# A change to a kernel

A Trainium2 kernel in raw Bass. Each change is traced through the code before it is run; then its result is given, and at the end why.

## The inputs

From the reference program:

~~~python
kernel_name = 'mk_prb_d2_jaxref_r4_43e25d'
~~~

The reference program's inputs, by name, type and shape:

~~~text
L0_attn_x: float32 [2, 2048, 256]
L0_attn_norm1_w: float32 [256]
L0_attn_W_in: float32 [256, 1064]
L0_attn_conv_w: float32 [544, 3]
L0_attn_conv_b: float32 [544]
L0_attn_dt_bias: float32 [8]
L0_attn_A_log: float32 [8]
L0_attn_D: float32 [8]
L0_attn_norm_gate_w: float32 [512]
L0_attn_W_out: float32 [512, 256]
L0_attn_norm2_w: float32 [256]
L0_attn_mlp_w1: float32 [256, 1024]
L0_attn_mlp_b1: float32 [1024]
L0_attn_mlp_w2: float32 [1024, 256]
L0_attn_mlp_b2: float32 [256]
L0_ffn_Wq: float32 [256, 256]
L0_ffn_routers: float32 [255, 256]
L0_ffn_leaf_keys: float32 [256, 256]
L0_ffn_leaf_values: float32 [256, 256]
L0_ffn_Wout_w: float32 [256, 256]
L0_ffn_Wout_b: float32 [256]
L1_attn_in_proj_w: float32 [1156, 256]
L1_attn_conv_w: float32 [640, 1, 4]
L1_attn_conv_b: float32 [640]
L1_attn_dt_bias: float32 [4]
L1_attn_A_log: float32 [4]
L1_attn_D_param: float32 [4]
L1_attn_norm_w: float32 [512]
L1_attn_out_proj_w: float32 [256, 512]
L1_ffn_Wr: float32 [256, 8]
L1_ffn_W1: float32 [8, 256, 1024]
L1_ffn_b1: float32 [8, 1024]
L1_ffn_W2: float32 [8, 1024, 256]
L1_ffn_b2: float32 [8, 256]
~~~

## The kernel

This version passes the check below. Parts that the changes do not touch are left out, as marked.

~~~python
import concourse.bass as bass
from concourse import mybir
from contextlib import ExitStack
P = 128
D = 256
KD = D // P
DI = 512
T = 512
CH = 4
NB, SEQ = 2, 2048
NT = NB * SEQ
STEPS = NT // T
# ... lines 13 to 19 left out
BUNCH = 16
# ... lines 21 to 37 left out
    def __init__(self, sem, per, base=0):
        self.sem, self.per, self.base = sem, per, base
    def wait_ge(self, eng, step, n):
        value = step * self.per + n
        if isinstance(value, int) and value <= 0:
            return
        eng.wait_ge(self.sem, value + self.base if self.base else value)
def counted(signal, per):
    return Signal(signal.sem, per, signal.base + STEPS * signal.per)
class Chain:
    def __init__(self, sem, per, base=0):
# ... lines 49 to 56 left out
    def put(self, ins):
        self.n += 1
        ins.then_inc(self.links.sem, 1)
# ... lines 60 to 65 left out
        self.name, self.taps, self.state, self.heads, self.cpart = name, taps, state, heads, cpart
        self.hp = DI // heads
# ... lines 68 to 87 left out
def program(nc, d, out):
    ctx = ExitStack()
    with ctx:
        def sb(name, shape, dt=fp32):
            return ctx.enter_context(nc.sbuf_tensor(name, shape, dt))
        def under(name, shape, dt, skip=0):
            with ExitStack() as room:
                if skip:
                    room.enter_context(nc.sbuf_tensor(name + "_skip", [P, skip], fp32))
                return room.enter_context(nc.sbuf_tensor(name, shape, dt))
        def sem(name):
            return ctx.enter_context(nc.semaphore(name))
# ... lines 100 to 108 left out
        W = []
        for L in LAYERS:
# ... lines 111 to 172 left out
        CC = sb("Ct", [P, T])
        Ct, C2 = CC[0:64, :], CC[64:P, :]
# ... lines 175 to 177 left out
        SS = sb("S", [P, DI])
        S1 = SS[:, 0:2 * P]
# ... lines 180 to 186 left out
        XD = sb("XD", [P, 2, DI])
        Bs = sb("Bs", [P, 2, 64])
        yb = sb("yb", [P, 2, DI])
# ... lines 190 to 200 left out
        UB, CB = (u, am[:, 0:5, :]), (Ct, am[0:64, 5, :])
# ... lines 202 to 207 left out
        DG = (tt[:, 0, :], tt[:, 1, :])
# ... lines 209 to 240 left out
        OL = sb("OL", [P, 2, BUNCH, P], bf16)
# ... lines 242 to 259 left out
        bank = [ctx.enter_context(nc.psum_tensor(f"bank{k}", [P, 512], fp32)) for k in range(8)]
# ... lines 261 to 300 left out
        for L in LAYERS[0:1]:
# ... lines 302 to 340 left out
        s0, s1, n = sets[0], Signals(), "m1_"
        s1.f_full = [sig(n + f"front_full{k}", len(LAYERS[1].front) // 2) for k in range(2)]
        s1.head_full = [sem(n + f"head_full{k}") for k in range(2)]
        s1.hT_loaded = [sig(n + f"hT_loaded{q}", 8) for q in range(2)]
        s1.x_loaded = [sig(n + f"x_loaded{q}", 8) for q in range(2)]
        s1.dA_stored, s1.thr_stored, s1.thr_loaded = (sig(n + name, 16) for name in (
            "decays_stored", "threshold_stored", "threshold_loaded"))
        s1.dA_loaded = [sig(n + f"decays_loaded{half}", 16) for half in range(2)]
        s1.e_in, s1.e_out, s1.a, s1.cum_full, s1.ex, s1.w_end, s1.dA, s1.dAT_full = (counted(x, 1) for x in (
            s0.e_in, s0.e_out, s0.a, s0.cum_full, s0.ex, s0.w_end, s0.r, s0.v))
        s1.sct_full, s1.sct, s1.thr = (sig(n + name) for name in (
            "scoresT_full", "scoresT_ready", "threshold_ready"))
        s1.dAT = counted(s0.hT, 2)
        s1.xb, s1.halo, s1.u, s1.xc = (counted(x, per) for x, per in ((s0.xb, 10), (s0.halo, 5), (s0.u, 5), (s0.xc, 6)))
        s1.yo_full = counted(s0.yo_full, 2 * CH)
# ... lines 356 to 359 left out
        s1.xd, s1.dg = counted(s0.xd, CH), sig(n + "dt_diagonals", CH)
        s1.halos = sig(n + "halos_cleared")
        s1.half = sig(n + "inter_half", CH)
        s1.E, s1.M, s1.rv = (sig(n + name, CH) for name in ("decays", "mask_ready", "y_var"))
# ... lines 364 to 419 left out
        def front_use(L, name):
            if name in L.head:
                n = L.head.index(name)
                return 2 + n % 2, n // 2
            n = L.front.index(name)
            return n % 2, n // 2
# ... lines 426 to 428 left out
        def front_wait(eng, L, s, i, name):
            k, m = front_use(L, name)
            s.f_full[k].wait_ge(eng, i, m + 1)
            return bank[k]
# ... lines 433 to 437 left out
        def front1(eng, kind, n):
            first = 1 if n == 0 else 2 * n
            later = 2 * n + (3 if n + 1 < TILES1 else 2)
            k, count = {"z": (0, first), "xt": (1, first), "inter": (0, later), "state": (1, later)}[kind]
            s1.f_full[k].wait_ge(eng, 0, count if n >= 0 else 0)
            return bank[k]
# ... lines 444 to 455 left out
        def open_front(pe, L, s, i, name):
            uses = L.head if name in L.head else L.front
            n = uses.index(name)
            before, step = (uses[n - 2], i) if n >= 2 else (uses[n - 2], i - 1)
            signal, count = front_reader(s, before)
            signal.wait_ge(pe, step, count)
            return bank[front_use(L, name)[0]]
# ... lines 463 to 469 left out
        def filled(ins, s, L, name):
            ins.then_inc(s.f_full[front_use(L, name)[0]].sem, 1)
        def back_filled(ins, name):
            ins.then_inc(b_full[back_use(name)[0]].sem, 1)
# ... lines 474 to 483 left out
        def _(sp):
# ... lines 485 to 608 left out
            def load_decays(i, half):
                s1.E.wait_ge(sp, i - 1, 2 * half + 2)
                sp.dma_start(dAB[half], dA_d[2 * i + half].partition_broadcast(P)).then_inc(s1.dA_loaded[half].sem, 16)
# ... lines 612 to 655 left out
        def _(pool):
# ... lines 657 to 676 left out
            def xrows(L, s, i, c):
                nh, hp, q = L.heads, L.hp, c % 2
                s.xsb.wait_ge(pool, i, c + 1)
                s.w_end.wait_ge(pool, i, 1)
                if c >= 2:
                    front_wait(pool, L, s, i, f"state{c-2}")
                else:
                    front_wait(pool, L, s, i - 1, f"state{c+2}")
# ... lines 685 to 784 left out
            def xrows1(i, c):
# ... lines 786 to 791 left out
                g.tensor_tensor(Xs[:, q, :].rearrange("p (h e) -> p h e", h=NH1), x3,
                                WEND[:, hd].unsqueeze(2).to_broadcast([P, NH1, P]), ALU.mult).then_inc(s1.xs.sem, 1)
# ... lines 794 to 856 left out
        def _(act):
# ... lines 858 to 864 left out
            def raw(L, s, i, j):
                blk = (j - 1) % 5
                p = front_wait(act, L, s, i, L.blocks[j])
                if j == 0:
                    front_wait(act, L, s, i - L.lag, "xt3")
# ... lines 870 to 874 left out
                a.activation(xbuf[:, blk, L.halo:L.halo + T], p[:, :], ACT.Copy).then_inc(s.xb.sem, 1)
# ... lines 876 to 884 left out
            def second_c(L, s, i):
                n, cp = L.state, L.cpart
                s.t1.wait_ge(act, i, 0)
                a.activation(C2[0:n, :], s.u_buf[cp:cp + n, 4, :], ACT.Silu).then_inc(s.c2.sem, 1)
# ... lines 889 to 895 left out
            def rows_turned(L, s, i):
                for k in range(KD):
                    p = front_wait(act, L, s, i, f"hT{k}")
                    front_wait(act, L, s, i - 1, "z3")
                    a.activation(s.hT_buf[:, k, :], p[:, :], ACT.Copy).then_inc(s.hT.sem, 1)
            def gates(L, s, i):
                leaf_sig.wait_ge(act, i, 0)
                gs_sig.wait_ge(act, i, 2)
                for k in range(2):
                    p = front_wait(act, L, s, i, f"gate{k}")
# ... lines 906 to 908 left out
            def chunk(L, s, i, c):
                q = c % 2
                p = front_wait(act, L, s, i, f"z{c}")
                s.yg.wait_ge(act, i, c - 1)
                a.activation(zs[:, q, :], p[:, :], ACT.Silu).then_inc(s.zs.sem, 1)
                p = front_wait(act, L, s, i, f"xt{c}")
                s.xdt.wait_ge(act, i, c - 1)
                s.xd.wait_ge(act, i, c - 1)
                a.activation(Xsb[:, q, :], p[:, :], ACT.Copy).then_inc(s.xsb.sem, 1)
            def square(L, s, i, c):
# ... lines 919 to 922 left out
                a.activation(junk[:, :], yb[:, c % 2, :], ACT.Square,
                             accum_out=ssq[:, c:c + 1]).then_inc(s.ssq.sem, 1)
            def transposed(L, s, i, c):
                s.yo_full.wait_ge(act, i, 2 * c + 1)
                a.activation(yT[:, :, :], YO[:, :].rearrange("p (k t) -> p k t", k=CH),
                             ACT.Copy).then_inc(s.yT.sem, 1)
# ... lines 929 to 939 left out
            def up_weights_high():
                act.wait_ge(w_up, 16 * W_UP)
                for k in range(KD):
                    for half in range(2):
                        a.activation(W1H[k][half], w1[:, k, half * HID // 2:(half + 1) * HID // 2], ACT.Copy,
                                     scale=n2w[:, k:k + 1]).then_inc(up_high, 1)
            def raw1(i, j):
                blk, n = (j - 1) % 5, 5 * i + j
                p = bank[(2 if i else 0) + n % 2]
                act.wait_ge(s1.head_full[n % 2], n // 2 + 1)
                if n == 0:
                    s0.g_full.wait_ge(act, STEPS - 1, CH)
                    s0.c2.wait_ge(act, STEPS - 1, 1)
                    s0.halo.wait_ge(act, STEPS - 1, 5)
                if j == 0:
                    front1(act, "xt", CH * (i - 1) - 1)
                    front1(act, "inter", CH * (i - 1) - 1)
                    s1.g_full.wait_ge(act, i - 2, CH)
                ub, w = UB[i % 2], W[1]["conv"]
                a.activation(ub[:, blk, :], p[:, :], ACT.Identity, bias=w[:, blk, 4:5],
                             scale=w[:, blk, 3:4]).then_inc(s1.xb.sem, 1)
                s1.halo.wait_ge(act, i - 1, j + 1)
                a.activation(xbuf[:, blk, 3:3 + T], p[:, :], ACT.Copy).then_inc(s1.xb.sem, 1)
            def silu1(i, j):
                blk = (j - 1) % 5
                ub, cb = UB[i % 2], CB[i % 2]
                s1.u.wait_ge(act, i, j + 1)
                if i == 0 and j == 0:
                    s0.t1.wait_ge(act, STEPS - 1, CH)
                if j == 0:
                    a.activation(cb[0:64, :], ub[64:P, 4, :], ACT.Silu).then_inc(s1.xc.sem, 1)
                    s1.xc.wait_ge(act, i, 1)
                    a.activation(ub[:, 4, :], ub[:, 4, :], ACT.Silu).then_inc(s1.xc.sem, 1)
                else:
                    a.activation(ub[:, blk, :], ub[:, blk, :], ACT.Silu).then_inc(s1.xc.sem, 1)
            def chunk1(i, c):
                q, n = c % 2, CH * i + c
                p = front1(act, "z", n)
# ... lines 978 to 982 left out
                p = front1(act, "xt", n)
                s1.xs.wait_ge(act, i, c - 1)
                s1.y0.wait_ge(act, i, c - 1)
                a.activation(Xsb[:, q, :], p[:, :], ACT.Copy).then_inc(s1.xsb.sem, 1)
                s1.xsb.wait_ge(act, i, c + 1)
                for k in range(NH1):
                    ins = a.activation(XD[:, q, P * k:P * (k + 1)], Xsb[:, q, P * k:P * (k + 1)], ACT.Copy,
                                       scale=W[1]["D"][:, k:k + 1])
                ins.then_inc(s1.xd.sem, 1)
            def step0(f, b, n):
                L, s = LAYERS[0], sets[0]
                def lT_copies():
                    for k in range(KD):
                        p = back_wait(act, b, f"lT{k}")
                        back_wait(act, b - 1, "down3")
                        a.activation(lT[:, k, :], p[:, :], ACT.Copy).then_inc(lT_sig.sem, 1)
                def h2T_copies():
                    for k in range(KD):
                        p = back_wait(act, b, f"h2T{k}")
                        back_wait(act, b - 1, "up7")
                        a.activation(h2Th[:, k, :], p[:, :], ACT.Copy).then_inc(h2T_sig.sem, 1)
# ... lines 1004 to 1058 left out
                if b is not None:
                    for k in range(2):
# ... lines 1061 to 1063 left out
                        a.activation(nT[:, :, 2 * P * k:2 * P * (k + 1)],
                                     p[:, :].rearrange("p (k n) -> p k n", k=KD), ACT.Copy).then_inc(nT_sig.sem, 1)
# ... lines 1066 to 1076 left out
            raw(LAYERS[0], sets[0], 0, 1)
            step0(0, None, 1)
            act.wait_ge(w_rest, 16 * W_REST)
            a.activation(W[1]["A"][:, :], W[1]["A"][:, :], ACT.Exp).then_inc(a_exp, 1)
            step0(1, 0, 2)
            with act.Fori(2, STEPS - 1) as i:
                step0(i, i - 1, i + 1)
            step0(STEPS - 1, STEPS - 2, None)
            step0(None, STEPS - 1, None)
            act.drain().then_inc(phase, 1)
            act.wait_ge(phase, 5)
            def dt_diagonals(n):
                s1.E.wait_ge(act, 0, n - 1)
                for k in range(NH1):
                    ins = a.activation(DG[n % 2][:, P * k:P * (k + 1)], ident[:, :], ACT.Copy,
                                       scale=DT[:, NH1 * n + k:NH1 * n + k + 1])
# ... lines 1093 to 1103 stand in the diff
                s1.yg.wait_ge(act, i, c + 1)
                s1.ssq.wait_ge(act, i, c)
                a.activation(junk[:, :], yb[:, c % 2, :], ACT.Square,
                             accum_out=ssq[:, c:c + 1]).then_inc(s1.ssq.sem, 1)
            def transposed1(i, c):
                s1.yo_full.wait_ge(act, i, 2 * c + 1)
                a.activation(yT[:, :, :], YO2[c % 2][:, :].rearrange("p (k t) -> p k t", k=CH),
                             ACT.Copy).then_inc(s1.yT.sem, 1)
            def high_w1(e, m):
                w1_loaded.wait_ge(act, e, 16)
                up_full.wait_ge(act, 2 * e - 1, 2 * m + 2)
                sl = slice(2 * m * P, 2 * (m + 1) * P)
                a.activation(w1h[:, :, sl], ws1[:, :, sl], ACT.Copy).then_inc(w1_high.sem, 1)
            def high_w2(e, m):
                w2_loaded.wait_ge(act, e, 16)
                down_full.wait_ge(act, 2 * e - 1, 2 * m + 2)
                sl = slice(2 * m, 2 * (m + 1))
                a.activation(w2h[:, sl, :], ws2[:, sl, :], ACT.Copy).then_inc(w2_high.sem, 1)
            def high_tokens(u):
                up_full.wait_ge(act, u - 1, HB)
                for k in range(KD):
                    xt_full.wait_ge(act, u, k + 1)
                    a.activation(xTh[:, k, :], bank[k][:, :], ACT.Copy).then_inc(xt_high.sem, 1)
# ... lines 1127 to 1133 left out
            a.activation(dAT[:, 1:P], INTRA[:, 1:P], ACT.Copy).then_inc(s1.dAT.sem, 1)
            dt_diagonals(0)
            dt_diagonals(1)
            for n in range(TILES1):
# ... lines 1138 to 1164 left out
                elif n == 3:
                    eb_loaded.wait_ge(act, 0, 32)
                    bias_steps.wait_ge(act, 0, 2)
                    a.activation(b2s[0:NE, :, :], b2f[:, :].unsqueeze(1).to_broadcast([NE, 2, D]),
                                 ACT.Copy).then_inc(bias_steps.sem, 1)
# ... lines 1170 to 1173 left out
            def hidden(u, j):
                up_full.wait_ge(act, u, j + 1)
                am_low.wait_ge(act, u, j - 1)
                a.activation(am2[:, j % 2, :], bank[j % 2][:, :], ACT.Gelu,
# ... lines 1178 to 1181 left out
                a.activation(amh[:, j % 4, :], am2[:, j % 2, :], ACT.Copy).then_inc(am_high.sem, 1)
# ... lines 1183 to 1206 left out
        def _(dve):
# ... lines 1208 to 1235 left out
            def fused_weights():
# ... lines 1237 to 1245 left out
                v.tensor_copy(ID0.rearrange("p (h t) -> p h t", h=4),
                              ident[:, :].unsqueeze(1).to_broadcast([P, 4, P])).then_inc(own, 1)
# ... lines 1248 to 1254 left out
            def up_weights_low(k):
                nonlocal count
                dve.wait_ge(up_high, 2 * KD)
                for half in range(2):
                    v.scalar_tensor_tensor(out=W1L[k][half], in0=w1[:, k, half * HID // 2:(half + 1) * HID // 2],
                                           scalar=n2w[:, k:k + 1], in1=W1H[k][half], op0=ALU.mult,
# ... lines 1261 to 1283 left out
            def dt_raw(L, s, i):
                n, nh = CH * L.heads, L.heads
                s.a.wait_ge(dve, i, 0)
                p = front_wait(dve, L, s, i, "dt")
                v.tensor_tensor(dts[:, 0, 0:n].rearrange("p (c h) -> p c h", c=CH),
                                p[:, 0:n].rearrange("p (c h) -> p c h", c=CH),
                                W[LAYERS.index(L)]["dtb"][:, :].unsqueeze(1).to_broadcast([P, CH, nh]),
# ... lines 1291 to 1295 left out
            def conv(L, s, i, j, ch):
# ... lines 1297 to 1299 left out
                for k in range(L.taps - 1):
                    if k:
                        ch.see(dve)
                    ins = v.scalar_tensor_tensor(out=s.u_buf[:, blk, :], in0=xbuf[:, blk, k:k + T],
                                                 scalar=w[:, blk, k:k + 1], in1=s.u_buf[:, blk, :], op0=ALU.mult,
                                                 op1=ALU.add)
                    if k < L.taps - 2:
                        ch.put(ins)
                    else:
                        ins.then_inc(s.u.sem, 1)
# ... lines 1310 to 1322 left out
            def softplus(L, s, i, ch):
                n, w = CH * L.heads, W[LAYERS.index(L)]
                x, _, ratio, square, series, positive, log_decay = (dts[:, k, 0:n] for k in range(7))
                def op(ins):
                    ch.put(ins)
# ... lines 1328 to 1340 left out
                op(v.tensor_tensor(log_decay.rearrange("p (c h) -> p c h", c=CH),
                                   s.dtv_buf[:, 0, 0:n].rearrange("p (c h) -> p c h", c=CH),
                                   w["A"][:, :].unsqueeze(1).to_broadcast([P, CH, L.heads]), ALU.mult))
                v.tensor_scalar(s.dtv_buf[:, 1, 0:n], log_decay, LIM, None, ALU.max).then_inc(s.a.sem, 1)
            def start(L, s, i, ch):
# ... lines 1346 to 1350 left out
                for half in range(2):
                    rows = slice(64 * half, 64 * (half + 1))
                    ch.put(v.tensor_copy(exs[rows, :].rearrange("p (c h) -> p c h", c=CH),
                                         s.ex_buf[rows, 2, 0:n].rearrange("p (c h) -> p c h", c=CH)
                                         [:, :, 4 * half:4 * half + 4]))
                ch.see(dve)
                s.S.wait_ge(dve, i, 0)
                v.tensor_scalar(S1, S1, flags[:, bass.ds(i, 1)], None, ALU.mult).then_inc(s.S.sem, 1)
            def layer_norm(L, s, i, between=None):
# ... lines 1360 to 1366 left out
                front_wait(dve, L, s, i - 1, "hT1")
# ... lines 1368 to 1382 left out
            def chunk(L, s, i, c, ch):
                q, nh, hp = c % 2, L.heads, L.hp
                s.g_full.wait_ge(dve, i, c + 1)
                if c >= 2:
                    front_wait(dve, L, s, i, f"state{c-2}")
                else:
                    front_wait(dve, L, s, i - 1, f"state{c+2}")
                v.tensor_copy(Bs[:, q, 0:L.state], BTP0[q][:, 0:L.state]).then_inc(s.bs.sem, 1)
                s.xsb.wait_ge(dve, i, c + 1)
                v.tensor_tensor(Xdt[:, q, :].rearrange("p (h e) -> p h e", h=nh),
                                Xsb[:, q, :].rearrange("p (h e) -> p h e", h=nh),
                                s.dtv_buf[:, 0, c * nh:(c + 1) * nh].unsqueeze(2).to_broadcast([P, nh, hp]),
                                ALU.mult).then_inc(s.xdt.sem, 1)
                for j in range(L.segs):
                    s.E.wait_ge(dve, i, c * L.segs + j + 1)
                    e3 = E0[c][:, 512 * j:512 * (j + 1)].rearrange("p (h t) -> p h t", h=4)
                    v.tensor_tensor(e3, e3, GP0[q].unsqueeze(1).to_broadcast([P, 4, P]), ALU.mult).then_inc(s.M.sem, 1)
            def scans(L, s, i, c):
                s.dA_loaded[c].wait_ge(dve, i, 16)
                for j in range(L.segs):
                    e = E0[c][:, 512 * j:512 * (j + 1)]
                    v.tensor_tensor_scan(e, e, ID0, 0.0, ALU.mult, ALU.add).then_inc(s.E.sem, 1)
# ... lines 1405 to 1421 stand in the diff
                                       ALU.mult))
                s.t1.wait_ge(dve, i, c + 1)
                s.xd.wait_ge(dve, i, c + 1)
                ch.put(v.tensor_tensor(yb[:, q, :], yb[:, q, :], XD[:, q, :], ALU.add))
                ch.see(dve)
                s.intra_full.wait_ge(dve, i, c + 1)
                v.tensor_tensor(yb[:, q, :], yb[:, q, :], INTRA[:, :], ALU.add).then_inc(s.y0.sem, 1)
                p = front_wait(dve, L, s, i, f"state{c}")
                v.tensor_tensor(S1, S1, p[:, 0:2 * P], ALU.add).then_inc(s.S.sem, 1)
                s.zs.wait_ge(dve, i, c + 1)
                s.y0.wait_ge(dve, i, c + 1)
                v.tensor_tensor(yb[:, q, :], yb[:, q, :], zs[:, q, :], ALU.mult).then_inc(s.yg.sem, 1)
            def mixed0(s, i, c):
                s.yo_full.wait_ge(dve, i, 2 * c + 2)
                s.ry.wait_ge(dve, i, c + 1)
                if c == 0:
# ... lines 1438 to 1442 left out
            def op(ins):
                dve1.put(ins)
                dve1.see(dve)
            def conv1(i, j):
                blk, ub, w = (j - 1) % 5, UB[i % 2], W[1]["conv"]
                s1.xb.wait_ge(dve, i, 2 * (j + 1))
                for k in range(3):
                    ins = v.scalar_tensor_tensor(out=ub[:, blk, :], in0=xbuf[:, blk, k:k + T],
                                                 scalar=w[:, blk, k:k + 1], in1=ub[:, blk, :], op0=ALU.mult,
                                                 op1=ALU.add)
                    if k < 2:
                        op(ins)
                    else:
                        ins.then_inc(s1.u.sem, 1)
# ... lines 1457 to 1461 left out
            def step0(n, f, b):
# ... lines 1463 to 1553 left out
                if b is not None:
# ... lines 1555 to 1562 left out
                    v.tensor_tensor(sx[:, 0, :, :], rtb[:, :, 0:NE],
                                    sm[:, 0, :].unsqueeze(2).to_broadcast([P, CH, NE]),
# ... lines 1565 to 1570 left out
                    v.tensor_tensor(SC[:, bass.ts(b, CH), :], sx[:, 1, :, :],
                                    sm[:, 2, :].unsqueeze(2).to_broadcast([P, CH, NE]),
# ... lines 1573 to 1602 left out
            v.tensor_copy(b2s[:, :, :].rearrange("p q n -> p (q n)").rearrange("p (a n) -> p a n", n=64),
                          ident[0:64, 64:P].unsqueeze(1).to_broadcast([64, 8, 64])).then_inc(bias_steps.sem, 1)
# ... lines 1605 to 1611 left out
            v.tensor_copy(G8.rearrange("p (a b) -> p a b", b=NE),
                          Q8.unsqueeze(1).to_broadcast([P, P // NE, NE])).then_inc(prepped, 1)
# ... lines 1614 to 1632 left out
            def count(n):
# ... lines 1634 to 1640 left out
                for j in range(3):
                    ins = v.tensor_scalar(hits1, SCT, cand[:, j:j + 1].bitcast(fp32), 0.0, ALU.is_ge, ALU.add,
# ... lines 1643 to 1645 left out
                    else:
                        ins.then_inc(cnt_sig.sem, 1)
            def threshold(n):
# ... lines 1649 to 1655 left out
                else:
                    op(v.tensor_scalar(okm[:, 0:3], CNT, float(CAP), -1.0, ALU.is_ge, ALU.mult))
                    for j, bit in enumerate((1, 3, 1)):
                        ins = v.scalar_tensor_tensor(out=thr1[:, :], in0=okm[:, j:j + 1], scalar=bit << (28 - 2 * n),
                                                     in1=thr1[:, :], op0=ALU.bitwise_and, op1=ALU.bitwise_xor)
                        if n == 14 and j == 2:
                            ins.then_inc(s1.thr.sem, 1)
# ... lines 1663 to 1709 left out
            def onehot(e, k):
                if k == 0:
                    dve.wait_ge(iotas, 6)
                ins = v.tensor_scalar(OL[:, k // BUNCH, k % BUNCH, :], iotab[:, :], lof[:, e, k:k + 1], None,
                                      ALU.is_equal)
                if k % BUNCH == BUNCH - 1:
                    ins.then_inc(ol_ready.sem, 1)
# ... lines 1717 to 1721 left out
            def chunk1(i, c):
                q, n, half = c % 2, CH * i + c, c // 2
# ... lines 1724 to 1728 left out
                s1.dA_loaded[half].wait_ge(dve, i, 16)
# ... lines 1730 to 1735 left out
                v.tensor_tensor(e3, e3, GP.unsqueeze(1).to_broadcast([P, NH1, P]), ALU.mult).then_inc(s1.M.sem, 1)
            def sums1(i, c):
                q, n = c % 2, CH * i + c
                s1.t1.wait_ge(dve, i, c + 1)
# ... lines 1740 to 1742 left out
                v.tensor_tensor(yb[:, q, :], yb[:, q, :], INTRA[:, :], ALU.add).then_inc(s1.y0.sem, 1)
                def gated1():
                    s1.zs.wait_ge(dve, i, c + 1)
                    s1.y0.wait_ge(dve, i, c + 1)
                    v.tensor_tensor(yb[:, q, :], yb[:, q, :], zs[:, q, :], ALU.mult).then_inc(s1.yg.sem, 1)
# ... lines 1748 to 1752 left out
                if (n + 1) % (CH * STEPS // NB) == 0:
                    v.memset(S1, 0.0).then_inc(s1.S.sem, 1)
                    gated1()
                    return
                for k in range(NH1 // 2):
                    sl = slice(P * k, P * (k + 1))
                    ins = v.scalar_tensor_tensor(out=S1[:, sl], in0=S1[:, sl],
                                                 scalar=EXS[:, 2 * n + k:2 * n + k + 1],
                                                 in1=p[:, sl], op0=ALU.mult, op1=ALU.add)
                ins.then_inc(s1.S.sem, 1)
# ... lines 1763 to 1771 left out
            def low_tokens(u):
                for k in range(KD):
                    xt_high.wait_ge(dve, u, k + 1)
                    v.tensor_tensor(xTl[:, k, :], bank[k][:, :], xTh[:, k, :],
                                    ALU.subtract).then_inc(xt_low.sem, 1)
            def low_w1(e, m):
                w1_high.wait_ge(dve, e, m + 1)
                sl = slice(2 * m * P, 2 * (m + 1) * P)
                v.tensor_tensor(w1l[:, :, sl], ws1[:, :, sl], w1h[:, :, sl], ALU.subtract).then_inc(w1_low.sem, 1)
            def low_w2(e, m):
                w2_high.wait_ge(dve, e, m + 1)
                sl = slice(2 * m, 2 * (m + 1))
                v.tensor_tensor(w2l[:, sl, :], ws2[:, sl, :], w2h[:, sl, :], ALU.subtract).then_inc(w2_low.sem, 1)
            s1.ex.wait_ge(dve, 0, 1)
            v.tensor_tensor(WEND, DT, EX[:, 1, :], ALU.mult).then_inc(s1.w_end.sem, 1)
            for half in range(2):
                rows = slice(64 * half, 64 * (half + 1))
                op(v.tensor_copy(EXS[rows, :].rearrange("p (t k) -> p t k", k=2),
                                 EX[rows, 2, :].rearrange("p (t h) -> p t h", h=NH1)[:, :, 2 * half:2 * half + 2]))
            count(0)
            chunk1(0, 0)
            for n in range(TILES1):
# ... lines 1794 to 1805 left out
                if n == 7:
                    bias_steps.wait_ge(dve, 0, 3)
                    v.tensor_tensor(b2s[32:32 + NE, :, :], b2f[:, :].unsqueeze(1).to_broadcast([NE, 2, D]),
# ... lines 1809 to 1832 left out
            def gates(u):
                q = u % 2
                gathered[q].wait_ge(dve, u // 2, 64)
                v.tensor_copy(gcol[:, q, :].unsqueeze(2),
                              xg[:, q, :, D + u // 2:D + u // 2 + 1]).then_inc(gcol_sig.sem, 1)
            def weighted(u):
# ... lines 1839 to 1842 left out
                for c in range(4):
                    v.tensor_scalar(ye[:, q, c, :], bank[2 + c // 2][:, (c % 2) * D:(c % 2 + 1) * D],
# ... lines 1845 to 1879 left out
        def _(pe):
            t = nc.tensor
            def mm(out_, lhsT, rhs, first=True, last=True):
                return t.matmul(out_, lhsT, rhs, start=first, stop=last)
            pe.wait_ge(w_fuse, 16 * W_FUSE)
            for k in range(KD):
                sl = slice(k * P, (k + 1) * P)
                for j in range(KD):
                    mm(BACK[k][:, 0:LEAVES], wq[:, j, sl], wrT[:, j, :], j == 0, j == KD - 1)
                for j in range(KD):
                    last = mm(BACK[k][:, LEAVES:2 * LEAVES], lvT[:, j, sl], woT[:, j, :], j == 0, j == KD - 1)
            last.then_inc(fused_full, 1)
            pe.wait_ge(consts, 9 + NB + 1)
            def cols(c):
                return slice(c * P, (c + 1) * P)
            def dt_proj(L, s, i):
                w, n = W[LAYERS.index(L)], L.heads
                p = open_front(pe, L, s, i, "dt")
                for c in range(CH):
                    for k in range(KD):
                        last = mm(p[:, c * n:(c + 1) * n], s.hT_buf[:, k, cols(c)], w["dt"][:, k, :], k == 0,
                                  k == 1)
                filled(last, s, L, "dt")
            def in_proj(L, s, i, j):
                w, name = W[LAYERS.index(L)], L.blocks[j]
                p = open_front(pe, L, s, i, name)
                for k in range(KD):
                    lhsT = w["bc"][:, k, :] if j == 0 else w["x"][:, k, cols(j - 1)]
                    last = mm(p[:, :], lhsT, s.hT_buf[:, k, :], k == 0, k == 1)
                filled(last, s, L, name)
            def decay_log_sums(L, s, i):
# ... lines 1911 to 1913 left out
                for j, mat in enumerate((triU, strL, ones)):
                    mm(CUM[:, 32 * j:32 * j + m], mat[:, :], s.dtv_buf[:, 1, 0:m])
# ... lines 1916 to 1920 left out
            def rows_turned(L, s, i):
                for k in range(KD):
                    p = open_front(pe, L, s, i, f"hT{k}")
                    for c in range(CH):
                        if k == 0:
                            h_sig.wait_ge(pe, i, c + 1)
                        last = t.transpose(p[:, cols(c)], h[:, c, cols(k)], ident[:, :])
                    filled(last, s, L, f"hT{k}")
            def gates(L, s, i):
                for g in range(2):
                    p = open_front(pe, L, s, i, f"gate{g}")
                    for c in range(2):
                        for k in range(KD):
                            last = mm(p[:, c * LEAVES:(c + 1) * LEAVES], s.hT_buf[:, k, cols(2 * g + c)],
                                      wg[:, k, :], k == 0, k == 1)
                    filled(last, s, L, f"gate{g}")
            def chunk(L, s, i, c):
                w = W[LAYERS.index(L)]
                q = c % 2
                p = open_front(pe, L, s, i, f"z{c}")
                for k in range(KD):
                    last = mm(p[:, :], s.hT_buf[:, k, cols(c)], w["z"][:, k, :], k == 0, k == 1)
                filled(last, s, L, f"z{c}")
                if c == 0:
                    s.xc.wait_ge(pe, i, 6)
                p = open_front(pe, L, s, i, f"xt{c}")
                for k in range(CH):
                    last = t.transpose(p[:, cols(k)], s.u_buf[:, k, cols(c)], ident[:, :])
                filled(last, s, L, f"xt{c}")
                n = L.state
                if c >= 2:
                    s.M.wait_ge(pe, i, (c - 1) * L.segs)
                if c == 0:
                    s.dA.wait_ge(pe, i, 1)
                mm(GP0[q], s.u_buf[0:n, 4, cols(c)], s.Ct_buf[0:n, cols(c)])
                t.transpose(BTP0[q][:, 0:n], s.u_buf[0:n, 4, cols(c)], ident[0:n, 0:n]).then_inc(s.g_full.sem, 1)
# ... lines 1957 to 1972 stand in the diff
                    if j % 4 == 0:
                        s.M.wait_ge(pe, i, c * L.segs + j // 4 + 1)
                    last = mm(INTRA[:, j * hp:(j + 1) * hp], E0[c][:, j * P:(j + 1) * P],
                              Xdt[:, q, j * hp:(j + 1) * hp])
                last.then_inc(s.intra_full.sem, 1)
            def y_turned(L, s, i, c):
                s.yg.wait_ge(pe, i, c + 1)
                s.x2.wait_ge(pe, i, c)
                for k in range(CH):
                    last = t.transpose(YO[:, cols(k)], yb[:, c % 2, cols(k)], ident[:, :])
                last.then_inc(s.yo_full.sem, 1)
            def project(L, s, i, c):
                w = W[LAYERS.index(L)]
                s.yT.wait_ge(pe, i, c + 1)
                for k in range(CH):
                    last = mm(YO[:, 0:D], yT[:, k, :], w["out"][:, k, :], k == 0, k == CH - 1)
                last.then_inc(s.yo_full.sem, 1)
            def up(b, j):
# ... lines 1991 to 1993 left out
                for k in range(KD):
                    high, low = W1H[k][a][:, cols(n)], W1L[k][a][:, cols(n)]
                    mm(p[:, :], high, h2Th[:, k, :], k == 0, False)
                    mm(p[:, :], high, h2Tl[:, k, :], False, False)
                    last = mm(p[:, :], low, h2Th[:, k, :], False, k == KD - 1)
                back_filled(last, f"up{j}")
            def turned(b, name, src, ready, rows):
                ready.wait_ge(pe, b, rows)
                for k in range(KD):
                    p = open_back(pe, b, f"{name}{k}")
                    for c in range(CH):
                        last = t.transpose(p[:, cols(c)], src[:, c, cols(k)], ident[:, :])
                    back_filled(last, f"{name}{k}")
            def down(b, c, first, last):
                p = open_back(pe, b, f"down{c}") if first == 0 else BACK[back_use(f"down{c}")[0]]
                parts = [(lT, wv, k) for k in range(KD)] + [(am, w2, k) for k in range(HB)]
                for n in range(first, last):
                    x, w, k = parts[n]
                    ins = mm(p[:, 0:D], x[:, k, cols(c)], w[:, k, :], n == 0, n == len(parts) - 1)
                if last == len(parts):
                    back_filled(ins, f"down{c}")
            def in_proj1(i, j):
                n, w = 5 * i + j, W[1]
                p = bank[(2 if i else 0) + n % 2]
                if n == 0:
                    s0.t1.wait_ge(pe, STEPS - 1, CH)
# ... lines 2020 to 2027 left out
                for k in range(KD):
                    lhsT = w["bc"][:, k, :] if j == 0 else w["x"][:, k, cols(j - 1)]
                    last = mm(p[:, :], lhsT, (hT, h2T)[i % 2][:, k, :], k == 0, k == 1)
                last.then_inc(s1.head_full[n % 2], 1)
            def open1(kind, n):
                if kind in ("z", "xt") and n >= 2:
                    (s1.t1, s1.S)[kind == "xt"].wait_ge(pe, 0, n - 1)
                elif kind in ("z", "xt"):
                    (s1.zs, s1.xsb)[kind == "xt"].wait_ge(pe, 0, n)
                else:
                    (s1.zs, s1.xsb)[kind == "state"].wait_ge(pe, 0, min(n + 2, TILES1))
                    if n + 1 == TILES1:
                        (s1.t1, s1.S)[kind == "state"].wait_ge(pe, 0, n)
                return bank[0 if kind in ("z", "inter") else 1]
            def filled1(ins, kind):
                ins.then_inc(s1.f_full[0 if kind in ("z", "inter") else 1].sem, 1)
            def z_xt1(i, c):
                ub, n = UB[i % 2], CH * i + c
                if n == 0:
                    s1.xb.wait_ge(pe, 0, 10)
                p = open1("z", n)
                for k in range(KD):
                    last = mm(p[:, :], (hT, h2T)[i % 2][:, k, cols(c)], W[1]["z"][:, k, :], k == 0, k == 1)
                filled1(last, "z")
                if c == 0:
                    s1.xc.wait_ge(pe, i, 6)
                p = open1("xt", n)
                for k in range(CH):
                    last = t.transpose(p[:, cols(k)], ub[:, k, cols(c)], ident[:, :])
                filled1(last, "xt")
            def step0(f, b, n):
# ... lines 2059 to 2118 left out
                if b is not None:
                    for g in range(2):
                        p = open_back(pe, b, f"nT{g}")
                        xo_sig.wait_ge(pe, b, 2 * g + 2)
                        for k in range(KD):
                            for c in range(2):
                                last = t.transpose(p[:, (2 * k + c) * P:(2 * k + c + 1) * P],
                                                   xo[:, 2 * g + c, cols(k)], ident[:, :])
# ... lines 2127 to 2131 left out
                if b is not None:
                    for g in range(2):
                        p = open_back(pe, b, f"rt{g}")
                        nT_sig.wait_ge(pe, b, g + 1)
                        for c in range(2):
                            for k in range(KD):
                                last = mm(p[:, c * NR:(c + 1) * NR], nT[:, k, cols(2 * g + c)], wr[:, k, :],
# ... lines 2139 to 2153 left out
            pe.drain().then_inc(phase, 1)
            pe.wait_ge(phase, 5)
            def chunk1(i, c):
                ub, cb, n = UB[i % 2], CB[i % 2], CH * i + c
                if n:
                    z_xt1(i, c)
                s1.bs.wait_ge(pe, i, c)
                s1.M.wait_ge(pe, i, c)
                if c != 1 and i < 5:
                    cnt_sig.wait_ge(pe, 3 * i + c - (c > 0), 1)
                    mm(CNT, G8, cnt[:, 0:3])
                mm(GP, ub[0:64, 4, cols(c)], cb[0:64, cols(c)])
                t.transpose(BTP[:, 0:64], ub[0:64, 4, cols(c)], ident[0:64, 0:64]).then_inc(s1.g_full.sem, 1)
            def recur1(i, c):
                ub, cb, n = UB[i % 2], CB[i % 2], CH * i + c
# ... lines 2169 to 2181 stand in the diff
                s1.xsb.wait_ge(pe, i, c + 1)
                s1.M.wait_ge(pe, i, c + 1)
                for k in range(NH1):
                    last = mm(INTRA[:, cols(k)], E[:, q, cols(k)], Xsb[:, q, cols(k)])
                last.then_inc(s1.intra_full.sem, 1)
            def y_turned1(i, c):
                s1.yg.wait_ge(pe, i, c + 1)
                s1.x2.wait_ge(pe, i, c - 1)
                for k in range(CH):
                    last = t.transpose(YO2[c % 2][:, cols(k)], yb[:, c % 2, cols(k)], ident[:, :])
                last.then_inc(s1.yo_full.sem, 1)
            def project1(i, c):
                s1.yT.wait_ge(pe, i, c + 1)
                for k in range(CH):
                    last = mm(YO2[c % 2][:, 0:D], yT[:, k, :], W[1]["out"][:, k, :], k == 0, k == CH - 1)
                last.then_inc(s1.yo_full.sem, 1)
            def slots(e, b):
                ol_ready.wait_ge(pe, 2 * e + b, 1)
                for k in range(BUNCH * b, BUNCH * (b + 1)):
                    last = mm(SLOTS[min(e, 1)], OL[:, b, k % BUNCH, :], OHR[:, k, :], k == 0, k == TILES - 1)
# ... lines 2202 to 2204 left out
            for k in range(2):
                last = t.transpose(YO[:, cols(k)], SC[:, 16 * k:16 * (k + 1), :].rearrange("p t e -> p (t e)"),
# ... lines 2207 to 2209 left out
            for j, mat in enumerate((triU, strL, ones)):
                last = mm(SEG[:, cols(j)], mat[:, :], ADT)
# ... lines 2212 to 2215 left out
            for n in range(TILES1):
# ... lines 2217 to 2231 left out
                if n == 23:
# ... lines 2233 to 2235 left out
                    mm(bank[2][:, :], triU[:, :], ge).then_inc(pre_full, 1)
                    mm(bank[3][:, :], ones[:, :], ge).then_inc(pre_full, 1)
# ... lines 2238 to 2242 left out
            def tokens(u):
                gathered[u % 2].wait_ge(pe, u // 2, 64)
                for k in range(KD):
                    gelu_sig.wait_ge(pe, u - 1, HB - 1 + k)
                    for c in range(4):
                        last = t.transpose(bank[k][:, cols(c)], xg[:, u % 2, c, cols(k)], ident[:, :])
                    last.then_inc(xt_full.sem, 1)
            y_turned1(STEPS - 1, CH - 1)
            s1.t1.wait_ge(pe, STEPS, 0)
# ... lines 2252 to 2255 left out
            def up(u, j):
# ... lines 2257 to 2263 left out
                for k in range(KD):
                    for n, (w, x) in enumerate(parts((w1h, xTh), (w1l, xTl))):
                        last = mm(bank[j % 2][:, :], w[:, k, cols(j)], x[:, k, :],
                                  k == 0 and n == 0, k == KD - 1 and n == 2)
                last.then_inc(up_full.sem, 1)
            def down(u, k):
                e = u // 2
                if k == 0:
                    bias_steps.wait_ge(pe, 0, 4)
                    ye_sig.wait_ge(pe, u - 1, 4)
                    for half in range(2):
                        mm(bank[2 + half][:, :], b2sel[:, e, :], b2s[:, :, :].rearrange("p q n -> p (q n)"),
# ... lines 2276 to 2279 left out
                for c in range(4):
                    for n, (x, w) in enumerate(parts((amh, w2h), (aml, w2l))):
                        last = mm(bank[2 + c // 2][:, (c % 2) * D:(c % 2 + 1) * D], x[:, k % 4, cols(c)],
# ... lines 2283 to 2298 left out
def kernel(**inputs):
# ... lines 2300 to 2315 left out
    for L, pre in zip(LAYERS, ("L0_attn_", "L1_attn_")):
        n, w = L.name, win[L.name]
        s, at = L.state, 2 * DI
# ... lines 2319 to 2352 left out
~~~

## The check

Each version is built for the chip and then run in the instruction-level simulator with its race detector on. The run must end, and the outputs must be finite and agree with the reference within bounds. A version can fail by a data race, a semaphore race, a deadlock, NaN or inf, wrong values, a read of memory that it has not written, or a refusal by the build. The simulator fills memory that was never written with NaN and refuses most reads of bytes that still belong to an earlier tile.

## Change 1, to the kernel above

~~~diff
--- before.py
+++ after.py
@@ -1093,11 +1093,13 @@
                 ins.then_inc(s1.dg.sem, 1)
             def inter_read(i, c):
                 q, n = c % 2, CH * i + c
-                p = front1(act, "inter", n)
+                s1.half.wait_ge(act, i, c + 1)
                 s1.yo_full.wait_ge(act, i, 2 * (c - 2) + 1)
                 s1.ssq.wait_ge(act, i, c - 1)
                 for k in range(NH1):
-                    ins = a.activation(yb[:, q, P * k:P * (k + 1)], p[:, P * k:P * (k + 1)], ACT.Copy,
+                    if k == 2:
+                        front1(act, "inter", n)
+                    ins = a.activation(yb[:, q, P * k:P * (k + 1)], bank[k // 2][:, P * k:P * (k + 1)], ACT.Copy,
                                        scale=EX[:, 0, NH1 * n + k:NH1 * n + k + 1])
                 ins.then_inc(s1.t1.sem, 1)
             def square1(i, c):
@@ -1405,17 +1407,22 @@
             def sums(L, s, i, c, ch):
                 q, nh, hp, n = c % 2, L.heads, L.hp, 64
                 ex3 = s.ex_buf[:, :, c * nh:(c + 1) * nh]
-                p = front_wait(dve, L, s, i, f"inter{c}")
+                p = bank[front_use(L, f"inter{c}")[0]], bank[front_use(L, f"state{c}")[0]]
+                s.half.wait_ge(dve, i, c + 1)
                 if c >= 2:
                     s.ssq.wait_ge(dve, i, c - 1)
                     s.yo_full.wait_ge(dve, i, 2 * (c - 2) + 1)
                 else:
                     s.ssq.wait_ge(dve, i - 1, c + 3)
                     s.yo_full.wait_ge(dve, i - 1, 2 * (c + 2) + 1)
-                v.tensor_tensor(yb[:, q, :].rearrange("p (h e) -> p h e", h=nh),
-                                p[:, :].rearrange("p (h e) -> p h e", h=nh),
-                                ex3[:, 0, :].unsqueeze(2).to_broadcast([P, nh, hp]),
-                                ALU.mult).then_inc(s.t1.sem, 1)
+                for half in range(2):
+                    sl, hs = slice(2 * P * half, 2 * P * (half + 1)), slice(nh // 2 * half, nh // 2 * (half + 1))
+                    if half:
+                        front_wait(dve, L, s, i, f"inter{c}")
+                    ins = v.tensor_tensor(yb[:, q, sl].rearrange("p (h e) -> p h e", h=nh // 2),
+                                          p[half][:, sl].rearrange("p (h e) -> p h e", h=nh // 2),
+                                          ex3[:, 0, hs].unsqueeze(2).to_broadcast([P, nh // 2, hp]), ALU.mult)
+                ins.then_inc(s.t1.sem, 1)
                 s.S.wait_ge(dve, i, c + 1)
                 s3 = S1.rearrange("p (h e) -> p h e", h=nh // 2)
                 ch.put(v.tensor_tensor(s3, s3, exs[:, 4 * c:4 * c + 4].unsqueeze(2).to_broadcast([P, nh // 2, hp]),
@@ -1957,16 +1964,15 @@
             def recur(L, s, i, c):
                 q, hp = c % 2, L.hp
                 p = open_front(pe, L, s, i, f"inter{c}")
+                r = open_front(pe, L, s, i, f"state{c}")
                 s.S.wait_ge(pe, i, c + 1)
+                s.c2.wait_ge(pe, i, 1)
                 mm(p[:, 0:2 * P], s.Ct_buf[:, cols(c)], S1[0:64, :]).then_inc(s.half.sem, 1)
-                r = open_front(pe, L, s, i, f"state{c}")
+                filled(mm(r[:, 2 * P:4 * P], C2[:, cols(c)], S1[64:P, :]), s, L, f"inter{c}")
                 s.bs.wait_ge(pe, i, c + 1)
                 s.xs.wait_ge(pe, i, c + 1)
                 mm(r[0:64, 0:2 * P], Bs[:, q, :], Xs[:, q, 0:2 * P])
                 filled(mm(r[64:P, 0:2 * P], Bs[:, q, :], Xs[:, q, 2 * P:4 * P]), s, L, f"state{c}")
-                s.half.wait_ge(pe, i, c + 1)
-                s.c2.wait_ge(pe, i, 1)
-                filled(mm(p[:, 2 * P:4 * P], C2[:, cols(c)], S1[64:P, :]), s, L, f"inter{c}")
                 s.y0.wait_ge(pe, i, c)
                 s.xdt.wait_ge(pe, i, c + 1)
                 for j in range(L.heads):
@@ -2169,13 +2175,12 @@
                 s1.bs.wait_ge(pe, i, c + 1)
                 s1.S.wait_ge(pe, i, c)
                 p = open1("inter", n)
+                r = open1("state", n)
                 mm(p[:, 0:2 * P], cb[0:64, cols(c)], S1[0:64, :]).then_inc(s1.half.sem, 1)
+                filled1(mm(r[:, 2 * P:4 * P], ub[64:P, 4, cols(c)], S1[64:P, :]), "inter")
                 s1.xs.wait_ge(pe, i, c + 1)
-                r = open1("state", n)
                 mm(r[0:64, 0:2 * P], Bs[:, c % 2, :], Xs[:, c % 2, 0:2 * P])
                 filled1(mm(r[64:P, 0:2 * P], Bs[:, c % 2, :], Xs[:, c % 2, 2 * P:4 * P]), "state")
-                s1.half.wait_ge(pe, i, c + 1)
-                filled1(mm(p[:, 2 * P:4 * P], ub[64:P, 4, cols(c)], S1[64:P, :]), "inter")
             def intra1(i, c):
                 q = c % 2
                 s1.y0.wait_ge(pe, i, c)
~~~

### Trace

1. Hunks in order.
 - ACT `inter_read`: first wait becomes `s1.half`; heads 0,1 read `bank[0]`, heads 2,3 read `bank[1]`; `front1(act, "inter", n)` moves to `k == 2`.
 - DVE `sums`: `p` becomes a pair (inter bank, state bank); `s.half` is waited first; the multiply into `yb` splits into columns 0:256 and 256:512.
 - PE `recur`: `open_front` for state and the `s.c2` wait move up; the `C2` product now goes to `r[:, 2 * P:4 * P]`, before the state matmuls; the PE wait on `s.half` goes.
 - PE `recur1`: the same with `open1("state", n)`, banks 0 and 1.

2. Does the first half have a valid producer signal? `mm(p[:, 0:2 * P], ...).then_inc(s1.half.sem, 1)` is unchanged, one increment per tile, and `sig(n + "inter_half", CH)` gives 4 per step. At i=0,c=0 ACT waits 1; at i=3,c=1 it waits 14; at i=7,c=3 it waits 32, the total. The increment rides on the matmul itself. The first half is sound. The layer-0 signal was already waited with `(i, c + 1)`, so its step arithmetic carries over.

3. Do the `f_full` counts still fit? `filled1(..., "inter")` still raises `f_full[0]` once per tile, though the matmul now writes bank 1. Order on index 0 is z0, z1, inter0, z2, inter1: `later = 2*n+3` gives 3 for n=0 and 5 for n=1; at n=31 `2*n+2` gives 64, as 32 z plus 32 inter. State counts on index 1 match in the same way. No increment is lost or doubled.

4. Do the removed PE waits expose a row-tile conflict? The removed `s.half` wait separated two writes into bank `p`: one from rows 0:64 of the array, one from rows 64:128. They now target different banks, so that pair needs no wait. The following state matmuls have K=128 and use rows 64:128 too, so they are not a disjoint row tile from the `C2` matmul; the Trainium skill does not say how a 64-row tile followed by a full-height one counts in one bank, but its TensorE page states that matmuls start and complete in program order.

5. Can opening state earlier deadlock? At n=0, `open1("inter", 0)` waits `zs` 2 and `open1("state", 0)` waits `xsb` 2. ACT produces `xsb` for tile 1 in `chunk1`, which waits `xs` and `y0` for `c - 1 = 0`: nothing for tile 0. At a middle n, `xsb` of tile n+1 needs `xs` and `y0` of tile n-1, which come before tile n's state. At n=31 the state open waits `S` 31, tile 30's update, which `recur1` already needs through `s1.S.wait_ge(pe, i, c)`. The old order also required this open before the second inter half, so ACT's old wait already included it. The same holds in `recur`: `s.c2` comes from `second_c`, which waits `s.t1` only with count 0 of the same step. No new cycle appears in the printed lines.

6. Do `has_written` flags damage a sum? The `C2` product is a complete group with start true; each state matmul is also complete on its own. A later `first_mm` clears bits, not data, and nothing accumulates afterwards. Columns 256:512 keep their values when state fills 0:256. The arithmetic is right.

7. Is bank 1 reused before heads 2,3 have been read? For `xt` of tile n+2, `open1` waits `s1.S` to n+1. DVE's `sums1` first waits `s1.t1` for that tile, and `t1` is on ACT's last read. So `S` implies the ACT reads ended. In layer 0 the state-bank reader is DVE's later `S1` addition, behind both multiplies. Reuse by later tiles is closed.

8. Who else touches bank 1 while heads 2,3 are read? At n=0, PE issues
 `filled1(mm(r[:, 2 * P:4 * P], ...), "inter")`, then
 `s1.xs.wait_ge(pe, i, c + 1)`, then
 `mm(r[0:64, 0:2 * P], ...)` and `mm(r[64:P, 0:2 * P], ...)`.
 ACT, released by `f_full[0]` = 3, reads `bank[1][:, 256:512]` over 128 partitions. Is there an edge from that read to the state writes? `s1.xs` is raised by Pool's row scaling, fed by `Xsb`; for a tile it does not depend on that tile's `t1`. The next wait that covers `t1` is after the state matmuls. In the other direction ACT waits only the inter count, not state's count on `f_full[1]`. So neither side waits for the other.

9. Is it harmless because the columns are disjoint? The first state matmul writes partitions 0:64 and the second 64:128, columns 0:256 of the same 2 KiB bank; together they cover all four quadrants that ACT reads. The Trainium skill's PSUM page states that two engines in one bank and quadrant collide even at disjoint columns, with wrong data and an error. Before the change, inter had a bank for itself and state the other, so this pair did not exist.

10. Layer 0 is checked the same way. DVE's half 1 reads `bank[...state{c}...][:, 256:512]` after `front_wait(dve, L, s, i, f"inter{c}")`. PE goes on after `s.bs.wait_ge(pe, i, c + 1)` and `s.xs.wait_ge(pe, i, c + 1)`. `bs` comes from DVE `chunk`, `xs` from Pool; neither is printed as depending on `t1` of chunk c. If `xs` is already high, as lookahead makes likely, the state matmuls run straight behind the `C2` matmul while DVE starts its read. Same unordered pair at i=0,c=0, in the middle and at the end.

11. Timing does not save it: ACT does heads 0,1 first, so its bank-1 read may fall during or after the state writes, but nothing fixes which. The operands themselves are legal: one PSUM input per DVE op, 256 columns per half, `nh // 2` heads by `hp` equals 256.

12. Weighing: counts, reuse, values and progress hold. What remains is PE writing a bank while DVE (layer 0, met first) or ACT (layer 1) reads it, with no semaphore between. If the detector compares only byte ranges the disjoint columns would let it pass; since a PSUM bank conflict counts as a race, the forecast is a data race in `sums` against `recur`.

Verdict before the run: it fails with a data race (chance of passing: 33 in 100).

### Result

The version failed with a data race.

~~~text
PsumBankConflict: PSUM bank conflict (core 0): DVE READ(bank1) and the earlier PE WRITE(bank1) both use PSUM bank 1, partitions 0-31, and nothing orders them: the earlier instruction is PE instruction #65 and engine DVE is only synchronized with PE instructions through #64.
Prior Instruction I-8952 :  PE Matmult wait:S[m0_x_end_ready]>=1 out=[dt.float32@bank1_set:[[512, 64], [1, 256]]] in=[dt.float32@Xs_set:[[1024, 128], [1, 256]], dt.float32@Bs_set:[[128, 128], [1, 64]]] start_tensor_calc=True stop_tensor_calc=True tile_size=(128, 64) tile_position=(0, 0) 
Current Instruction I-5032 : DVE TensorTensor wait:S[m0_front_full0]>=8 out=[dt.float32@yb_set+256:[[1024, 128], [1, 256]]] in=[dt.float32@bank1_set+256:[[512, 128], [1, 256]], dt.float32@ex_set+4:[[96, 128], [1, 4], [0, 64]]] op=AluOpType.mult  update:S[m0_inter_read]++1
~~~

## Trying a fix

Step 10 found it for layer 0: PE instruction #65 is chunk 0's first state matmul into bank1, columns 0:256; DVE's half 1 reads column 256 on, its `m0_front_full0`>=8 covering PE only through #64. Step 8 names the ACT twin. Both reads need state's count.

~~~diff
--- before.py
+++ after.py
@@ -1100,4 +1100,5 @@
                     if k == 2:
                         front1(act, "inter", n)
+                        front1(act, "state", n)
                     ins = a.activation(yb[:, q, P * k:P * (k + 1)], bank[k // 2][:, P * k:P * (k + 1)], ACT.Copy,
                                        scale=EX[:, 0, NH1 * n + k:NH1 * n + k + 1])
@@ -1420,4 +1421,5 @@
                     if half:
                         front_wait(dve, L, s, i, f"inter{c}")
+                        front_wait(dve, L, s, i, f"state{c}")
                     ins = v.tensor_tensor(yb[:, q, sl].rearrange("p (h e) -> p h e", h=nh // 2),
                                           p[half][:, sl].rearrange("p (h e) -> p h e", h=nh // 2),
~~~

Each second-half read now follows both state matmuls, and the bank's next user waits for `S`, which follows `t1`, or, after layer 1's last tile, for `t1` itself. The new risk is a cycle, but before the change PE issued state ahead of the inter increment, so these readers already depended on `bs` and `xs`. No count changes. What remains is a second fault behind the first, perhaps PE's 64-row and full-height writes sharing a bank, although #65 followed the `C2` product without complaint. Chance of passing: 83 in 100.

The patched version passed the check.

The run shows that the check finds no fault in the patched version; since the patch orders the layer 0 and layer 1 pairs together, it does not show whether the layer 1 pair was a second fault behind the first. The patched version was not run on a chip. In layer 0, the try's statement that the bank's next user waits for `S` rests on `front_reader`, whose body is left out. The patch cures the fault. It gives up the overlap of each second-half read with the state products, while the early first half and PE's dropped `s.half` wait stay. "Both reads need state's count" is too strong: a PE wait on `t1` before state would order them too. The ACT hunk was not tested alone.

## Why change 1 failed

The deciding rule comes from the message, and the Trainium skill's PSUM page agrees: two engines must not use one bank and quadrant at once, whichever columns they touch.

Before the change, inter and state had separate banks, so an inter wait was enough; PE also raised the inter count only after the state matmuls.

A chip would be harmed when the accesses overlap: the same page measures `PSUM_COLLISION` and wrong read data for this pairing.

The trace in hindsight. The trace's forecast was right. Step 10 decided it, finding DVE's second half unordered with the state matmuls in layer 0; step 9 supplied the bank and quadrant rule.

The result settles step 12's doubt about a detector that compares only byte ranges: it compares banks and partitions.

Step 8 rests partly on the left-out body of `xrows1`, and step 10 on left-out Pool lines plus "as lookahead makes likely". The message confirms the layer 0 pair. Step 9's "inter had a bank for itself" is too strong: in layer 1 `open1` gives bank 0 to z as well, and the old code only kept inter and state apart.

No run showed the layer 1 pair of step 8 failing, since the layer 0 failure came first; the patched version orders it. Step 4's question about a 64-row matmul followed by a full-height one in one bank stays open for the chip; the check accepts that order.

To carry over. When a result moves into a PSUM bank that other instructions also write, check that its reader on another engine is ordered against every such write in a quadrant that it reads, even if the columns differ.
